# A change to a kernel

A Trainium2 kernel in raw Bass. Each change is traced through the code before it is run; then its result is given, and at the end why.

## The inputs

From the reference program:

~~~python
kernel_name = 'mk_adaln_ffn_d1_seqx_r2_e0f863'
~~~

The reference program's inputs, by name, type and shape:

~~~text
x: float32 [16, 512, 512]
itok_B_0_2: int32 [16]
L0_cond_W1: float32 [512, 128]
L0_cond_b1: float32 [128]
L0_cond_v: float32 [128]
L0_ffn_ln_gamma: float32 [512]
L0_ffn_ln_beta: float32 [512]
L0_ffn_fc1_q: int32 [512, 2048]
L0_ffn_fc1_scales: float32 [4, 2048]
L0_ffn_fc1_bias: float32 [2048]
L0_ffn_fc2_q: int32 [2048, 512]
L0_ffn_fc2_scales: float32 [16, 512]
L0_ffn_fc2_bias: float32 [512]
~~~

## The kernel

This version passes the check below. Parts that the changes do not touch are left out, as marked.

~~~python
from contextlib import ExitStack
import concourse.bass as bass
from concourse import mybir
ALU = mybir.AluOpType
ACT = mybir.ActivationFunctionType
AX_X = mybir.AxisListType.X
F32 = mybir.dt.float32
F32R = mybir.dt.float32r
I32 = mybir.dt.int32
P = 128
Q = 32
NEG = -1e30
EPS = 1e-5
def build(nc, x, itok, cond_w, cond_b, cond_v, gamma, beta, fc1_q, fc1_s, fc1_b, fc2_q, fc2_s, fc2_b, out):
    B, S, D = x.shape
    F = fc1_q.shape[1]
    NJ = S // P
    ND = D // P
# ... lines 19 to 25 stand in the diff
    POOL_CONSTS = 7
    HALF = S // 2
    DVE_CONSTS = 16
    A_FIRST, A_STEPS = 41, 47
    with ExitStack() as ctx:
        def sb(name, shape, dt=F32):
            return ctx.enter_context(nc.sbuf_tensor(name, shape, dt))
# ... lines 33 to 45 stand in the diff
        hT_lo = sb("hT_lo", [P, ND, S], F32R)
        xt = [sb(f"x{p}", [P, NJ, D]) for p in range(2)]
        scratch = sb("scratch", [P, NJ * SLOT])
        with ExitStack() as early:
            x_cols = [early.enter_context(nc.sbuf_tensor(f"x_cols{s}", [P, S], F32)) for s in range(ND)]
        xs_hi = [sb(f"xs_hi{i}", [P, D], F32R) for i in range(2)]
        xs_lo = [sb(f"xs_lo{i}", [P, D], F32R) for i in range(2)]
        with ExitStack() as shared:
            h_cols = shared.enter_context(nc.sbuf_tensor("h_cols", [P, NJ * ND, P], F32))
        h_f = [h_cols[:, i * NJ:(i + 1) * NJ, :].rearrange("p j n -> p (j n)") for i in range(2)]
# ... lines 56 to 60 left out
        y_f = [sb(f"y_f{i}", [P, S]) for i in range(2)]
        y_hi = [sb(f"y_hi{i}", [P, S], F32R) for i in range(2)]
        y_lo = [sb(f"y_lo{i}", [P, S], F32R) for i in range(2)]
# ... lines 64 to 73 left out
        ones = sb("ones", [P, Q])
        vec_rows = sb("vec_rows", [NROWS, P])
        vec_cols = sb("vec_cols", [P, NROWS])
        gam = vec_cols[:, 0:ND]
        bet = vec_cols[:, ND:2 * ND]
# ... lines 79 to 84 stand in the diff
        is1 = sb("is1", [P, B])
        row_i = sb("row_i", [P, NJ], I32)
        blk_i = sb("blk_i", [P, NJ], I32)
        blk_d = sb("blk_d", [P, NJ])
        part_i = sb("part_i", [P, 2], I32)
# ... lines 90 to 104 left out
        s_col = small()
        e_arg = small()
        m_sel = small()
        m_col = sb("m_col", [P, 1])
# ... lines 109 to 120 left out
        p_f = scratch[:, 2 * S:3 * S]
        c_f = scratch[:, 3 * S + Q:4 * S + Q]
        pooled = [scratch[:, J * D:(J + 1) * D] for J in range(NJ)]
        xt_rows = [scratch[:, s * S:(s + 1) * S] for s in range(ND)]
        wc_f = scratch[:, S:S + ND * P]
        def by_block(ap):
            return ap.rearrange("p (j n) -> p j n", j=NJ)
        def f32(ap):
            return ap.bitcast(F32)
        def bank(name):
            return ctx.enter_context(nc.psum_tensor(name, [P, 512], F32))
        z_ps = [bank(f"z_ps{r}") for r in range(NJ)]
        y_ps = [bank(f"y_ps{i}") for i in range(2)]
        a_ps = [bank(f"a_ps{i}") for i in range(2)]
        wc_in = sem("wc_in")
        rows_in = sem("rows_in")
        rows_tr = sem("rows_tr")
        cols_ready = sem("cols_ready")
# ... lines 139 to 149 left out
        w1_in = [sem(f"w1_in{g}") for g in range(ND)]
        w2_in = [sem(f"w2_in{g}") for g in range(ND)]
        w1_unit = {k0: sem(f"w1_unit{k0}") for k0, _ in UNITS1}
        w2_unit = {k0: sem(f"w2_unit{k0}") for k0, _ in UNITS2}
# ... lines 154 to 157 left out
        h_turned = sem("h_turned")
# ... lines 159 to 167 left out
        args_ready = sem("args_ready")
        exp_done = sem("exp_done")
# ... lines 170 to 173 left out
        xs_used = sem("xs_used")
# ... lines 175 to 184 left out
        bias_added = sem("bias_added")
        h_ready = sem("h_ready")
        h_tr = sem("h_tr")
# ... lines 188 to 243 stand in the diff
            return isinstance(b, int) and b == B - 1
        def xs_buffers(a, n):
            if is_first(a) and n >= 2:
                return y_hi[n - 2][:], y_lo[n - 2][:]
            return xs_hi[n % 2][:], xs_lo[n % 2][:]
        def first_xt(J):
            cols = slice(J * P, (J + 1) * P)
            return z_ps[J][:].rearrange("p (s n) -> p s n", s=ND), hT_hi[:, :, cols], hT_lo[:, :, cols]
        def xt_buffers(a, s):
            hi, lo = ((part_hi, part_lo), (coef, u_rows))[s % 2]
# ... lines 254 to 260 stand in the diff
        block = ctx.enter_context(nc.Block())
        @block.sync
        def _(sp):
            x_dram = x.rearrange("b (j p) d -> (b j) p d", p=P)
            out_dram = out.rearrange("b (j p) d -> (b j) p d", p=P)
            def load_x(a, p, blocks):
                for J in blocks:
                    sp.dma_start(xt[p][:, J, :], x_dram[bass.ds(a * NJ + J, 1), :, :].rearrange("a p d -> p (a d)")).then_inc(x_in[p][J], 16)
            x_split = x.rearrange("b (i q) d -> b q i d", q=Q)
            def load_columns(a):
                for s in range(ND):
                    for j in range(P // Q):
                        cols = slice(s * P + j * Q, s * P + (j + 1) * Q)
                        sp.dma_start(x_cols[s][j * Q:(j + 1) * Q, :].rearrange("q (i d) -> q i d", d=Q),
                                     x_split[bass.ds(a, 1), :, :, cols].rearrange("a q i d -> q (a i) d")).then_inc(cols_in[s], 16)
# ... lines 276 to 286 stand in the diff
                sp.dma_start(s2[:, rows, :], fc2_s[rows, :].rearrange("(o k) d -> o k d", o=1).to_broadcast([P, NG, D])).then_inc(w2_in[g], 16)
            load_x(0, 0, range(2))
            sp.dma_start(wc_f.rearrange("p (c a) -> p c a", c=ND), cond_w.rearrange("(c p) a -> p c a", p=P)).then_inc(wc_in, 16)
            sp.dma_start(tok_i[:], itok.rearrange("(o d) -> o d", o=1).to_broadcast([P, B])).then_inc(tok_in, 16)
# ... lines 291 to 293 left out
            sp.dma_start(b2h[:], fc2_b.rearrange("(o d) -> o d", o=1).to_broadcast([P, D])).then_inc(bias_in, 16)
            load_w1(1)
            load_x(1, 1, range(NJ))
            load_w2(1)
# ... lines 298 to 303 stand in the diff
                rows = scratch[:, 0:NJ * D].rearrange("p (n d) -> p n d", d=P)
                sp.wait_ge(h_ready, a * NJ + NJ)
                for i in range(P // Q):
                    for j in range(P // Q):
# ... lines 308 to 317 stand in the diff
                    sp.wait_ge(stored[J], b * 16)
                    sp.dma_start(xt[p][:, J, :], x_dram[bass.ds((b + 1) * NJ + J, 1), :, :].rearrange("a p d -> p (a d)")).then_inc(x_in[p][J], 16)
            turn(1, 0)
            turn(2, 1)
            with sp.Fori(1, B // 2 - 1) as i:
                turn(i * 2 + 1, 0)
# ... lines 324 to 331 left out
        def _(pool):
            done = [0]
            def link(ins):
                done[0] += 1
                ins.then_inc(pool_const, 1)
                pool.wait_ge(pool_const, done[0])
# ... lines 338 to 388 left out
            for n in range(NJ):
                hi, lo = xs_buffers(0, n)
                pool.wait_ge(xs_hi_done, n + 1)
                g.tensor_tensor(lo, xt[0][:, n, :], f32(hi), ALU.subtract).then_inc(xs_ready, 1)
# ... lines 393 to 395 left out
            with pool.Fori(0, B // 2 - 1) as i:
                stage_a(i * 2 + 1, 1)
                stage_a(i * 2 + 2, 0)
            stage_a(B - 1, 1)
        @block.scalar
        def _(act):
# ... lines 402 to 407 stand in the diff
                if is_first(a):
                    act.wait_ge(xt_tr, s + 1)
                else:
# ... lines 411 to 413 left out
                whole, hi, _ = xt_buffers(a, s)
                copy(hi, whole).then_inc(xt_hi, 1)
            def tanh(a, n):
                if is_first(a):
                    cols = slice(n * HALF, (n + 1) * HALF)
                    act.wait_ge(cols_ready, 1)
                    act.wait_ge(at_done, 2 * (n + 1))
                    nc.scalar.activation(th[:, cols], (a_ps[1], y_ps[1])[n][:, cols], ACT.Tanh, bias=b1c).then_inc((tanh_half, tanh_done)[n], 1)
                else:
                    act.wait_ge(at_done, a * NJ + NJ)
                    nc.scalar.activation(th, a_ps[1][:], ACT.Tanh, bias=b1c).then_inc(tanh_done, 1)
            def xs_hi_part(a, n):
                act.wait_ge(x_in[0][n], 16)
                copy(xs_buffers(a, n)[0], xt[0][:, n, :]).then_inc(xs_hi_done, 1)
            def scores(a, _):
                act.wait_ge(sc_mm, a + 1)
                copy(sc_row, a_ps[0][:]).then_inc(sc_ready, 1)
            def exp_e(a, _):
# ... lines 432 to 444 stand in the diff
            def first_coef(a, _):
                act.wait_ge(exp_done, 6)
                copy(coef[:], c_f).then_inc(coef_hi, 1)
            def u_hi_part(a, _):
                act.wait_ge(u_done, a + 1)
                copy(u_rows[:], a_ps[0][:]).then_inc(u_hi, 1)
            def pool_rows(a, J):
# ... lines 452 to 454 left out
                nc.scalar.activation(pooled[J], a_ps[J % 2][:], ACT.Copy, scale=c_row[:, J:J + 1]).then_inc(pooled_done, 1)
            def h_scaled(a, c):
                act.wait_ge(h_tr, a * ND + (c + 1))
                if c >= 2:
                    act.wait_ge(hT_done, a * ND + (c - 1))
                src = z_ps[c] if is_first(a) else a_ps[c % 2]
                nc.scalar.activation(h_f[c % 2], src[:], ACT.Identity, bias=bet[:, c:c + 1],
# ... lines 462 to 526 stand in the diff
            done = [0]
            def link(ins):
                done[0] += 1
                ins.then_inc(dve_const, 1)
                dve.wait_ge(dve_const, done[0])
            link(v.memset(e_all[:], 0.0))
# ... lines 533 to 548 left out
            def split_wc():
# ... lines 550 to 552 left out
                v.tensor_tensor(wc_flat[1], wc_f, f32(wc_flat[0]), ALU.subtract).then_inc(cond_ready, 1)
            def sum_identities():
                link(v.tensor_reduce(ident_q[:], ident[:].rearrange("p (q n) -> p n q", n=Q), AX_X, ALU.add))
            def vector_columns():
                dve.wait_ge(rows_tr, 1)
# ... lines 558 to 563 stand in the diff
                def count(self, ins):
                    self.n += 1
                    ins.then_inc(dve_step, 1)
                def wait(self):
                    dve.wait_ge(dve_step, self.base + self.n)
                def __call__(self, ins):
                    self.count(ins)
                    self.wait()
# ... lines 572 to 576 left out
            def xt_lo_part(a, s, p, ch):
                dve.wait_ge(xt_hi, a * NJ + (s + 1))
                whole, hi, lo = xt_buffers(a, s)
                v.tensor_tensor(lo, whole, f32(hi), ALU.subtract).then_inc(xt_ready, 1)
            def split_x(a, n, p, ch):
                hi, lo = xs_buffers(a, n)
# ... lines 583 to 667 left out
            def normalise(a, _, p, ch):
                for J in range(NJ):
                    dve.wait_ge(res_added, a * NJ + (J + 1))
                    v.tensor_scalar(pooled[J], pooled[J], mv[:, J, 0:1], rstd[1][:, J:J + 1], ALU.subtract,
                                    ALU.mult).then_inc(h_ready, 1)
            def turn_h(a, c, p, ch):
# ... lines 674 to 685 stand in the diff
            steps = {"TURNH": turn_h, "SPLITH": split_h, "TURN": turn_columns, "XT": xt_lo_part, "PAR": params, "SCAN": scans, "COLS": columns, "ROWMAX": row_max,
# ... lines 687 to 708 stand in the diff
                    dve.wait_ge(fc2_done, b * NF + (k - 1))
                if not is_first(b):
# ... lines 711 to 743 stand in the diff
                    weights[name](n)
                elif name == "COLUMNS":
                    vector_columns()
                elif name == "WC":
# ... lines 748 to 767 stand in the diff
            def keep_busy(n):
                for _ in range(n):
                    mm(z_ps[0][:], wc_hi[:, 0, :], wc_hi[:].rearrange("p c a -> p (c a)"), start=True, stop=True)
            def keep_busy_early(n):
                zeros = e_all[:].rearrange("p j q -> p (j q)")
                for _ in range(n):
                    mm(y_ps[0][:, 0:P], zeros, zeros, start=True, stop=True)
            def transpose_first_x(J):
                pe.wait_ge(x_in[0][J], 16)
                for s in range(ND):
# ... lines 778 to 784 stand in the diff
                o = (a_ps[1], y_ps[1])[n][:, cols]
                pe.wait_ge((cond_ready, cols_ready)[n], 1)
                pe.wait_ge(xt_ready, 2 * (n + 1))
                for s in range(ND):
                    mm(o, wc_hi[:, s, :], hT_hi[:, s, cols], start=(s == 0), stop=False)
                    mm(o, wc_hi[:, s, :], hT_lo[:, s, cols], start=False, stop=False)
                    last = mm(o, wc_lo[:, s, :], hT_hi[:, s, cols], start=False, stop=(s == ND - 1))
                last.then_inc(at_done, 2)
            def scores_first(n):
                cols = slice(n * HALF, (n + 1) * HALF)
# ... lines 795 to 797 left out
                last = mm(a_ps[0][:, cols], v_bc[:], th[:, cols], start=True, stop=True)
                if n == 1:
                    last.then_inc(sc_mm, 1)
            def score_columns():
                for J in range(NJ):
                    last = mm(y_ps[0][:, 2 * J:2 * J + 2], th[:, J * P:(J + 1) * P], v_bc[:, 0:2], start=True, stop=True)
# ... lines 804 to 838 left out
            def pool_block(a, J, p):
# ... lines 840 to 848 left out
                hi, lo = xs_buffers(a, J)
# ... lines 850 to 854 left out
                mm(o, coef[:, cols], u_rows[:], start=False, stop=True).then_inc(pz_done, 1)
            def transpose_first_h(J):
                pe.wait_ge(h_ready, J + 1)
                for c in range(ND):
                    last = nc.tensor.transpose(z_ps[c][:, J * P:(J + 1) * P], pooled[J][:, c * P:(c + 1) * P], ident[:])
                    if J == NJ - 1:
                        last.then_inc(h_tr, 1)
            def transpose_h(a, c):
                if c == 0:
                    pe.wait_ge(h_ready, a * NJ + NJ)
                if c >= 2:
                    pe.wait_ge(h_affine, a * ND + (c - 1))
# ... lines 867 to 942 stand in the diff
            transpose_first_x(0)
            transpose_first_x(1)
            transpose_rows()
# ... lines 946 to 956 left out
            for name, n in PE_FIRST:
                if name == "DSUM":
# ... lines 959 to 961 left out
                    for arguments in (1, 2):
                        pe.wait_ge(args_ready, arguments)
# ... lines 964 to 967 left out
                keep_busy(4)
            pe.wait_ge(dve_step, 38)
            keep_busy(3)
# ... lines 971 to 983 stand in the diff
def kernel(**inputs):
    import numpy as _np
    import concourse.bacc as _bacc
# ... lines 987 to 994 left out
    shape = arrays["in_x_dram"].shape
# ... lines 996 to 999 left out
~~~

## The check

Each version is built for the chip and then run in the instruction-level simulator with its race detector on. The run must end, and the outputs must be finite and agree with the reference within bounds. A version can fail by a data race, a semaphore race, a deadlock, NaN or inf, wrong values, a read of memory that it has not written, or a refusal by the build. The simulator fills memory that was never written with NaN and refuses most reads of bytes that still belong to an earlier tile. The race detector takes semaphore waits and drains, with what follows from them, as order. Queue order serves between TensorE's matmuls and transposes, except in the row-tile case below; on another engine it does not order a compute instruction's write after an earlier compute instruction's read, whatever the distance. It also counts as data races, when nothing orders them, two engines on one PSUM bank and 32-partition quadrant, reads included; two matmuls from different row tiles of one tiling mode into one bank and quadrant; and two Pool instructions in which different Q7 cores both read or both write the same 16 partitions, the cores being counted from each operand's start partition. A wait on an engine's compute instruction covers its earlier compute instructions. Most reads of SBUF or PSUM bytes last written under another tensor's name are refused, padding included.

## Change 1, to the kernel above

~~~diff
--- before.py
+++ after.py
@@ -19,7 +19,11 @@
     NF = F // P
     UNITS1 = ((0, 2), (2, 3), (3, 4), (4, 6), (6, 8), (8, 10), (10, 12), (12, 16))
     UNITS2 = ((0, 1), (1, 2), (2, 4), (4, 6), (6, 8), (8, 10), (10, 12), (12, 16))
-    NROWS = 2 * ND + NF + 2
+    NROWS = 2 * ND + NF + 2 + ND * NF
+    NG = NF // ND
+    NH = NF // 2
+    SLOTS = 2 * NF
+    PARTS = 2 * (ND - 1) * NH
     assert tuple(cond_w.shape) == (D, P)
     assert S == 512 and D == 512 and NJ == 4 and ND == 4 and NF == 16 and B % 2 == 0
     SLOT = 544
@@ -33,13 +37,14 @@
         def sem(name):
             return ctx.enter_context(nc.semaphore(name))
         with ExitStack() as raw:
-            q1, s1, q2, s2 = (raw.enter_context(nc.sbuf_tensor(name, shape, dt)) for name, shape, dt in (
-                ("fc1_codes", [P, ND, F], I32), ("fc1_scaled", [P, ND, F], F32),
+            q1, q2, s2 = (raw.enter_context(nc.sbuf_tensor(name, shape, dt)) for name, shape, dt in (
+                ("fc1_codes", [P, ND, F], I32),
                 ("fc2_codes", [P, NF, D], I32), ("fc2_scaled", [P, NF, D], F32)))
-        w1_hi = sb("w1_hi", [P, ND, F], F32R)
-        w1_lo = sb("w1_lo", [P, ND, F], F32R)
+        w1 = sb("w1", [P, ND, F], F32R)
         w2_hi = sb("w2_hi", [P, NF, D], F32R)
         w2_lo = sb("w2_lo", [P, NF, D], F32R)
+        e1 = [sb(f"e1_{i}", [P, ND, NG * P]) for i in range(2)]
+        h_rows = sb("h_rows", [P, ND, S])
         wc_hi = sb("wc_hi", [P, ND, P], F32R)
         wc_lo = sb("wc_lo", [P, ND, P], F32R)
         hT_hi = sb("hT_hi", [P, ND, S], F32R)
@@ -79,6 +84,10 @@
         b1 = vec_cols[:, 2 * ND:2 * ND + NF]
         v_col = vec_cols[:, 2 * ND + NF:2 * ND + NF + 1]
         b1c = vec_cols[:, 2 * ND + NF + 1:2 * ND + NF + 2]
+        s1_col = vec_cols[:, 2 * ND + NF + 2:NROWS]
+        mant = sb("mant", [P, ND * NF])
+        inv_mant = sb("inv_mant", [P, ND * NF])
+        ratio = sb("ratio", [P, (ND - 1) * NF])
         tok_i = sb("tok_i", [P, B], I32)
         tok = sb("tok", [P, B])
         is0 = sb("is0", [P, B])
@@ -188,56 +197,61 @@
         h_affine = sem("h_affine")
         hT_hi_done = sem("hT_hi_done")
         hT_done = sem("hT_done")
+        part_done = sem("part_done")
+        scaled = sem("scaled")
+        ratio_ready = sem("ratio_ready")
         fc1_done = sem("fc1_done")
         silu_done = sem("silu_done")
         yhi_done = sem("yhi_done")
         split_done = sem("split_done")
         fc2_done = sem("fc2_done")
         final_done = sem("final_done")
-        last_rows = sem("last_rows")
-        LAST = 2 * NF - 4
-        PE_PLAN = {7: [("AT", 0)], 8: [("AT", 1)], 9: [("AT", 2)], 10: [("AT", 3)], 11: [("SC", 0)], 17: [("USUM", 0), ("U", 0)], 19: [("DSUM", 0)],
-                   21: [("PZ", 0)], 22: [("PZ", 1)], 23: [("PZ", 2)], 24: [("PZ", 3)]}
-        ACT_PLAN = {6: [("XT", 0)], 7: [("XT", 1)], 8: [("XT", 2)], 9: [("XT", 3)], 10: [("TANH", 0)],
-                    11: [("SC", 0)], 15: [("EXPE", 0), ("EXP", 0)], 17: [("U", 0)], 21: [("PZ", 0)], 22: [("PZ", 1)],
-                    23: [("PZ", 2)], 24: [("PZ", 3)]}
-        DVE_PLAN = {5: [("TURN", 0)], 6: [("TURN", 1), ("XT", 0)], 7: [("TURN", 2), ("XT", 1)],
-                    8: [("TURN", 3), ("XT", 2)], 9: [("XT", 3)], 10: [("PAR", 0)],
-                    11: [("SCAN", 0)], 12: [("COLS", 0)], 13: [("ROWMAX", 0)], 14: [("ARGS", 0)], 15: [("XS", 0)],
-                    16: [("PC", 0)], 17: [("USUM", 0)], 18: [("U", 0), ("XS", 1)], 19: [("DSUM", 0)],
-                    21: [("LN", 0), ("XS", 2)], 22: [("LN", 1), ("XS", 3)], 23: [("LN", 2)], 24: [("LN", 3)],
-                    25: [("RSTD", 0)], 26: [("H", 0)]}
+        z_rows = sem("z_rows")
+        PE_PLAN = {-2: [("AT", 0)], -1: [("AT", 1)], 0: [("AT", 2)], 1: [("AT", 3)], 2: [("SC", 0)],
+                   9: [("USUM", 0), ("U", 0)], 11: [("DSUM", 0)], 13: [("PZ", 0)], 14: [("PZ", 1)], 15: [("PZ", 2)],
+                   16: [("PZ", 3)]}
+        ACT_PLAN = {-4: [("XT", 0)], -3: [("XT", 1)], -1: [("XT", 2)], 0: [("XT", 3)], 1: [("TANH", 0)], 2: [("SC", 0)],
+                    7: [("EXPE", 0), ("EXP", 0)], 8: [("EXP", 1)], 9: [("EXP", 2)], 10: [("U", 0)], 13: [("PZ", 0)],
+                    14: [("PZ", 1)], 15: [("PZ", 2)], 16: [("PZ", 3)]}
+        DVE_PLAN = {-4: [("TURN", 0), ("TURN", 1)], -3: [("XT", 0), ("TURN", 2)], -2: [("XT", 1), ("TURN", 3)],
+                    -1: [("XT", 2)], 0: [("XT", 3)], 1: [("PAR", 0)], 3: [("SCAN", 0)], 4: [("COLS", 0)],
+                    5: [("ROWMAX", 0)], 6: [("ARGS", 0)], 7: [("XS", 0)], 10: [("PC", 0), ("USUM", 0)],
+                    11: [("U", 0), ("XS", 1)], 12: [("DSUM", 0)], 14: [("LN", 0), ("XS", 2)],
+                    15: [("LN", 1), ("XS", 3)], 16: [("LN", 2)], 17: [("LN", 3)], 18: [("RSTD", 0)], 19: [("H", 0)]}
+        PE_TURN = {24: [("TH", 0), ("TH", 1)], 25: [("TH", 2)], 26: [("TH", 3)]}
+        ACT_TURN = {24: [("HF", 0)], 25: [("HF", 1)], 26: [("HF", 2)], 27: [("HF", 3)]}
+        DVE_TURN = {25: [("SPLITH", 0)], 26: [("SPLITH", 1)], 27: [("SPLITH", 2)], 28: [("SPLITH", 3)]}
+        ACT_MOVED = {25: [("AFFINE", 0), ("AFFINE", 1)], 26: [("AFFINE", 2), ("AFFINE", 3)]}
+        DVE_MOVED = {24: [("TURNH", 0), ("TURNH", 1), ("TURNH", 2), ("TURNH", 3)], 26: [("SPLITH", 0), ("SPLITH", 1)],
+                     27: [("SPLITH", 2)], 28: [("SPLITH", 3)]}
+        DELAY = 4
         PE_FIRST = [("USUM", 0), ("U", 0), ("DSUM", 0), ("PZ", 0), ("PZ", 1), ("PZ", 2), ("PZ", 3)]
         ACT_FIRST = [("XT", 0), ("XT", 1), ("XT", 2), ("XT", 3), ("XSH", 0), ("TANH", 0), ("XSH", 1), ("TANH", 1),
                      ("XSH", 2), ("XSH", 3), ("EXPE", 0), ("USUM", 0), ("U", 0), ("EXP", 0), ("COEF", 0), ("PZ", 0),
-                     ("PZ", 1), ("PZ", 2), ("PZ", 3), ("W1", 0), ("W1", 2)]
+                     ("PZ", 1), ("PZ", 2), ("PZ", 3)]
         DVE_FIRST = [("XT", 0), ("WC", 0), ("XT", 1), ("XT", 2), ("XT", 3), ("COLUMNS", 0), ("PAR", 0), ("IDQ", 0),
                      ("SCAN", 0), ("COLS", 0), ("ROWMAX", 0), ("ARGS", 0), ("U", 0), ("PC", 0), ("DSUM", 0),
-                     ("D1", 0), ("LN", 0), ("LN", 1), ("D1", 2), ("LN", 2), ("LN", 3), ("RSTD", 0), ("H", 0), ("L1", 0)]
-        DVE_LATE = {0: [("D1", 3), ("D2", 1), ("L1", 3)], 1: [("L2", 1), ("D1", 4)], 2: [("L1", 4), ("D2", 2)],
-                    3: [("L2", 2)], 4: [("D1", 6)], 5: [("D2", 4), ("L1", 6)], 6: [("L2", 4), ("D1", 8)],
-                    7: [("D2", 6), ("L1", 8)], 8: [("L2", 6)], 9: [("D1", 10)], 10: [("D2", 8), ("L1", 10)],
-                    11: [("L2", 8)], 14: [("D2", 10)], 15: [("D1", 12), ("L2", 10)], 16: [("D2", 12)], 17: [("L1", 12)],
-                    19: [("L2", 12)]}
-        ACT_LATE = {0: [("W1", 3)], 1: [("W2", 1), ("W1", 4)], 2: [("W2", 2)], 4: [("W1", 6)], 5: [("W2", 4)],
-                    6: [("W1", 8)], 7: [("W2", 6)], 9: [("W1", 10)], 10: [("W2", 8)], 14: [("W2", 10)],
-                    16: [("W1", 12)], 17: [("W2", 12)]}
-        PE_STEADY = {1: [("AT", 0)], 2: [("AT", 1)], 3: [("AT", 2)], 4: [("AT", 3)], 5: [("SC", 0)],
-                     11: [("USUM", 0), ("U", 0)], 13: [("DSUM", 0)], 15: [("PZ", 0)], 16: [("PZ", 1)],
-                     17: [("PZ", 2)], 18: [("PZ", 3)]}
-        ACT_STEADY = {0: [("XT", 0)], 1: [("XT", 1)], 2: [("XT", 2)], 3: [("XT", 3)], 4: [("TANH", 0)], 5: [("SC", 0)],
-                      9: [("EXPE", 0), ("EXP", 0)], 11: [("U", 0)], 15: [("PZ", 0)], 16: [("PZ", 1)], 17: [("PZ", 2)],
-                      18: [("PZ", 3)], 26: [("AFFINE", 0), ("AFFINE", 1), ("AFFINE", 2), ("AFFINE", 3)]}
-        DVE_STEADY = {0: [("TURN", 0), ("TURN", 1), ("XT", 0)], 1: [("TURN", 2), ("XT", 1)], 2: [("TURN", 3), ("XT", 2)],
-                      3: [("XT", 3)], 4: [("PAR", 0)], 5: [("SCAN", 0)], 6: [("COLS", 0)], 7: [("ROWMAX", 0)],
-                      8: [("ARGS", 0)], 9: [("XS", 0)], 10: [("PC", 0)], 11: [("USUM", 0)], 12: [("U", 0), ("XS", 1)],
-                      13: [("DSUM", 0)], 15: [("LN", 0), ("XS", 2)], 16: [("LN", 1), ("XS", 3)], 17: [("LN", 2)],
-                      18: [("LN", 3)], 19: [("RSTD", 0)], 20: [("H", 0)],
-                      26: [("TURNH", 0), ("TURNH", 1), ("TURNH", 2), ("TURNH", 3)], 27: [("SPLITH", 0), ("SPLITH", 1)]}
+                     ("D1", 0), ("LN", 0), ("LN", 1), ("D1", 2), ("LN", 2), ("LN", 3), ("RATIO", 0), ("RSTD", 0), ("H", 0)]
+        DVE_LATE = {0: [("L2", 1), ("D1", 4)], 1: [("D2", 2)], 3: [("L2", 2)], 4: [("D2", 4)], 5: [("D1", 6)], 6: [("L2", 4)],
+                    8: [("D2", 6)], 9: [("D1", 8)], 10: [("L2", 6)], 12: [("D2", 8)], 13: [("D1", 10)], 14: [("L2", 8)],
+                    16: [("D2", 10)], 17: [("D1", 12)], 18: [("L2", 10)], 19: [("D2", 12)], 22: [("L2", 12)]}
+        ACT_LATE = {2: [("W2", 2)], 5: [("W2", 4)], 9: [("W2", 6)], 13: [("W2", 8)], 17: [("W2", 10)], 20: [("W2", 12)]}
         def by_pe(a):
             return isinstance(a, int) and a <= 1
-        def plan(b, early, steady):
-            return early if isinstance(b, int) and b == 0 else steady
+        def cond_steps(b, i, steps, turn, moved):
+            first = isinstance(b, int) and b == 0
+            out = []
+            if not (isinstance(b, int) and b == B - 1):
+                out += [(1, name, n) for name, n in steps.get(i - DELAY if first else i, []) if first or i >= 0]
+                out += [(1, name, n) for name, n in (turn if first else moved).get(i, [])]
+            if not (isinstance(b, int) and b >= B - 2):
+                out += [(2, name, n) for name, n in steps.get(i - SLOTS, [])]
+            return out
+        def fc1_slot(i):
+            g, c = divmod(i + 5, ND)
+            return g // NH, 2 * (g % NH), c
+        def part_count(b, k, c):
+            return b * PARTS + (k // 2) * 2 * (ND - 1) + c * 2 + k % 2 + 1
         def is_first(a):
             return isinstance(a, int) and a == 0
         def is_last(b):
@@ -254,7 +268,9 @@
             return first_xt(s) if is_first(a) else (xt_rows[s], hi[:], lo[:])
         def w1_views(k0):
             cols = slice(k0 * P, dict(UNITS1)[k0] * P)
-            return tuple(t[:, :, cols] for t in (q1, s1, w1_hi, w1_lo))
+            g = k0 // NG
+            part = slice((k0 - g * NG) * P, (dict(UNITS1)[k0] - g * NG) * P)
+            return q1[:, :, cols], e1[g % 2][:, :, part], w1[:, :, cols]
         def w2_views(k0):
             part = slice(k0, dict(UNITS2)[k0])
             return tuple(t[:, part, :] for t in (q2, s2, w2_hi, w2_lo))
@@ -276,11 +292,10 @@
             def store(b, p, J):
                 sp.wait_ge(final_done, b * NJ + (J + 1))
                 sp.dma_start(out_dram[bass.ds(b * NJ + J, 1), :, :].rearrange("a p d -> p (a d)"), xt[p][:, J, :]).then_inc(stored[J], 16)
-            NG = NF // ND
             def load_w1(g):
                 cols = slice(g * NG * P, (g + 1) * NG * P)
                 sp.dma_start(q1[:, :, cols], fc1_q[:, cols].rearrange("(c p) f -> p c f", p=P)).then_inc(w1_in[g], 16)
-                sp.dma_start(s1[:, :, cols], fc1_s[:, cols].rearrange("(o k) f -> o k f", o=1).to_broadcast([P, ND, NG * P])).then_inc(w1_in[g], 16)
+                sp.dma_start(e1[g % 2][:], fc1_s[:, cols].rearrange("(o k) f -> o k f", o=1).to_broadcast([P, ND, NG * P])).then_inc(w1_in[g], 16)
             def load_w2(g):
                 rows = slice(g * NG, (g + 1) * NG)
                 sp.dma_start(q2[:, rows, :], fc2_q[g * NG * P:(g + 1) * NG * P, :].rearrange("(k p) d -> p k d", p=P)).then_inc(w2_in[g], 16)
@@ -298,6 +313,9 @@
             sp.wait_ge(xs_used, NJ)
             load_columns(1)
             for g in range(2, ND):
+                for k0 in w1_unit:
+                    if k0 // NG == g - 2:
+                        sp.wait_ge(w1_unit[k0], 2)
                 load_w1(g)
                 load_w2(g)
             def move_h(a):
@@ -308,10 +326,10 @@
                         piece = slice(j * Q, (j + 1) * Q)
                         sp.dma_start(h_cols[piece, :, i * Q:(i + 1) * Q], rows[i * Q:(i + 1) * Q, :, piece]).then_inc(h_moved, 16)
             def turn(b, p):
+                sp.wait_ge(xs_used, (b + 1) * NJ)
+                load_columns(b + 1)
                 if not by_pe(b):
                     move_h(b)
-                sp.wait_ge(xs_used, (b + 1) * NJ)
-                load_columns(b + 1)
                 for J in range(NJ):
                     store(b - 1, p, J)
                 for J in range(NJ):
@@ -402,6 +420,7 @@
             rows = [(gamma, 0, ND), (beta, ND, ND), (fc1_b, 2 * ND, NF), (cond_v, 2 * ND + NF, 1), (cond_b, 2 * ND + NF + 1, 1)]
             for vector, r0, n in rows:
                 act.dma_start(vec_rows[r0:r0 + n, :], vector.rearrange("(c p) -> c p", p=P)).then_inc(rows_in, 16)
+            act.dma_start(vec_rows[2 * ND + NF + 2:NROWS, :], fc1_s.rearrange("c (k p) -> (c k) p", p=P)).then_inc(rows_in, 16)
             def copy(o, i):
                 return nc.scalar.activation(o, i, ACT.Copy)
             def xt_hi_part(a, s):
@@ -432,13 +451,15 @@
                 act.wait_ge(earg_ready, a + 1)
                 nc.scalar.activation(e_all[:, :, 0:3], e_arg[:].rearrange("p (j o) -> p j o", o=1).to_broadcast([P, NJ, 3]),
                                      ACT.Exp).then_inc(exp_done, 1)
-            def exps(a, _):
+            def exps(a, n):
                 act.wait_ge(args_ready, a * 2 + 1)
-                for J in range(NJ):
-                    blk = p_f[:, J * P:(J + 1) * P]
-                    nc.scalar.activation(blk, blk, ACT.Exp, bias=s_col[:, J:J + 1]).then_inc(exp_done, 1)
-                act.wait_ge(args_ready, a * 2 + 2)
-                nc.scalar.activation(c_f, c_f, ACT.Exp, bias=m_col[:, 0:1]).then_inc(exp_done, 1)
+                for J in range(NJ) if is_first(a) else (2 * n, 2 * n + 1):
+                    if J < NJ:
+                        blk = p_f[:, J * P:(J + 1) * P]
+                        nc.scalar.activation(blk, blk, ACT.Exp, bias=s_col[:, J:J + 1]).then_inc(exp_done, 1)
+                if is_first(a) or n == 2:
+                    act.wait_ge(args_ready, a * 2 + 2)
+                    nc.scalar.activation(c_f, c_f, ACT.Exp, bias=m_col[:, 0:1]).then_inc(exp_done, 1)
             def first_usum(a, _):
                 act.wait_ge(usum_done, 1)
                 nc.scalar.activation(u_sums[:], a_ps[1][:, 0:1].to_broadcast([P, Q]), ACT.Copy, scale=row_kind[:, 3:4]).then_inc(usum_ready, 1)
@@ -462,65 +483,75 @@
                                      scale=gam[:, c:c + 1]).then_inc(h_affine, 1)
             def h_scaled_rows(a, c):
                 act.wait_ge(h_turned, (a - 2) * ND + (c + 1))
-                nc.scalar.activation(xt_rows[c], xt_rows[c], ACT.Identity, bias=bet[:, c:c + 1],
+                nc.scalar.activation(h_rows[:, c, :], h_rows[:, c, :], ACT.Identity, bias=bet[:, c:c + 1],
                                      scale=gam[:, c:c + 1]).then_inc(h_affine, 1)
-            steps = {"AFFINE": h_scaled_rows, "XT": xt_hi_part, "TANH": tanh, "XSH": xs_hi_part, "SC": scores, "EXPE": exp_e, "EXP": exps,
+            steps = {"AFFINE": h_scaled_rows, "HF": h_scaled, "XT": xt_hi_part, "TANH": tanh, "XSH": xs_hi_part, "SC": scores, "EXPE": exp_e, "EXP": exps,
                      "USUM": first_usum, "COEF": first_coef, "U": u_hi_part, "PZ": pool_rows}
             def silu(b, k):
                 act.wait_ge(fc1_done, b * NF + (k + 1))
                 if k >= 2 or not is_first(b):
                     act.wait_ge(split_done, b * NF + (k - 1))
-                nc.scalar.activation(y_f[k % 2][:], y_ps[k % 2][:], ACT.Silu, bias=b1[:, k:k + 1]).then_inc(silu_done, 1)
+                nc.scalar.activation(y_f[k % 2][:], y_ps[k % 2][:], ACT.Silu, bias=b1[:, k:k + 1],
+                                     scale=mant[:, (ND - 1) * NF + k:(ND - 1) * NF + k + 1]).then_inc(silu_done, 1)
+            def rescale(b, k, c):
+                act.wait_ge(part_done, part_count(b, k, c))
+                nc.scalar.activation(y_ps[k % 2][:], y_ps[k % 2][:], ACT.Copy, scale=ratio[:, c * NF + k:c * NF + k + 1]).then_inc(scaled, 1)
             def y_hi_part(k):
                 act.wait_ge(silu_done, k + 1)
                 if k >= 2:
                     act.wait_ge(fc2_done, k - 1)
                 copy(y_hi[k % 2][:], y_f[k % 2][:]).then_inc(yhi_done, 1)
-            def w1_hi_part(k0):
-                _, wf, hi, _ = w1_views(k0)
-                act.wait_ge(w1_unit[k0], 1)
-                copy(hi, wf).then_inc(w1_unit[k0], 1)
             def w2_hi_part(k0):
                 _, wf, hi, _ = w2_views(k0)
                 act.wait_ge(w2_unit[k0], 1)
                 nc.scalar.activation(hi, wf, ACT.Copy, scale=0.5).then_inc(w2_unit[k0], 1)
-            weights = {"W1": w1_hi_part, "W2": w2_hi_part}
-            def ffn(b, with_a, first=False):
-                silu(b, 0)
-                if first:
-                    y_hi_part(0)
-                    w2_hi_part(0)
-                silu(b, 1)
-                for h in range(LAST):
-                    if h % 2 == 0:
-                        if first:
-                            y_hi_part(h // 2 + 1)
-                        silu(b, h // 2 + 2)
-                    if first:
-                        for name, k0 in ACT_LATE.get(h, []):
+            weights = {"W2": w2_hi_part}
+            def ffn(b):
+                for i in range(SLOTS):
+                    ahead, k, c = fc1_slot(i)
+                    if not (ahead and is_last(b)):
+                        for t in (k, k + 1):
+                            if c < ND - 1:
+                                rescale(b + ahead, t, c)
+                            else:
+                                silu(b + ahead, t)
+                    if is_first(b) and i % 4 == 0:
+                        y_hi_part(i // 2 + 1)
+                    if is_first(b) and i % 4 == 3 and i < SLOTS - 1:
+                        y_hi_part((i + 1) // 2)
+                    for ahead, name, n in cond_steps(b, i, ACT_PLAN, ACT_TURN, ACT_MOVED):
+                        steps[name](b + ahead, n)
+                    if is_first(b):
+                        for name, k0 in ACT_LATE.get(i, []):
                             weights[name](k0)
-                    if with_a:
-                        for name, n in plan(b, ACT_PLAN, ACT_STEADY).get(h, []):
-                            steps[name](b + 1, n)
-                if first:
-                    y_hi_part(NF - 1)
-                if with_a and by_pe(b + 1):
-                    for c in range(ND):
-                        h_scaled(b + 1, c)
             for name, n in ACT_FIRST:
                 if name in weights:
                     weights[name](n)
                 else:
                     steps[name](0, n)
-            for c in range(ND):
+            for c in range(3):
                 h_scaled(0, c)
-            ffn(0, True, True)
-            ffn(1, True)
+            act.wait_ge(ratio_ready, 1)
+            for t in (0, 1):
+                rescale(0, t, 0)
+            h_scaled(0, 3)
+            for c in (1, 2):
+                for t in (0, 1):
+                    rescale(0, t, c)
+            for t in (0, 1):
+                silu(0, t)
+            y_hi_part(0)
+            for k0 in (0, 1):
+                w2_hi_part(k0)
+            for t in (2, 3):
+                rescale(0, t, 0)
+            ffn(0)
+            ffn(1)
             with act.Fori(1, B // 2 - 1) as i:
-                ffn(i * 2, True)
-                ffn(i * 2 + 1, True)
-            ffn(B - 2, True)
-            ffn(B - 1, False)
+                ffn(i * 2)
+                ffn(i * 2 + 1)
+            ffn(B - 2)
+            ffn(B - 1)
         @block.vector
         def _(dve):
             v = nc.vector
@@ -558,6 +589,13 @@
                 v.tensor_copy(vec_cols[:], y_ps[1][:, 0:NROWS]).then_inc(cols_ready, 1)
                 dve.wait_ge(cols_ready, 1)
                 v.tensor_copy(v_bc[:], v_col.to_broadcast([P, P])).then_inc(v_ready, 1)
+            def scale_ratios():
+                dve.wait_ge(cols_ready, 1)
+                bits = mant[:].bitcast(I32)
+                link(v.tensor_scalar(bits, s1_col.bitcast(I32), 9, 9, ALU.logical_shift_left, ALU.logical_shift_right))
+                link(v.tensor_tensor(bits, bits, ones[:, 0:1].bitcast(I32).to_broadcast([P, ND * NF]), ALU.bitwise_or))
+                link(v.reciprocal(inv_mant[:], mant[:]))
+                v.tensor_tensor(ratio[:], mant[:, 0:(ND - 1) * NF], inv_mant[:, NF:ND * NF], ALU.mult).then_inc(ratio_ready, 1)
             class Chain:
                 def __init__(self, a):
                     self.base, self.n = 0 if is_first(a) else a * A_STEPS - (A_STEPS - A_FIRST), 0
@@ -674,12 +712,15 @@
                 if c == 0:
                     dve.wait_ge(h_moved, (a - 1) * 256)
                 chunk = h_cols[:].rearrange("p (j c) n -> p j c n", j=NJ)[:, :, c, :]
-                v.transpose(by_block(xt_rows[c]), chunk).then_inc(h_turned, 1)
+                v.transpose(by_block(h_rows[:, c, :]), chunk).then_inc(h_turned, 1)
             def split_h(a, c, p=None, ch=None):
                 dve.wait_ge(h_affine, a * ND + (c + 1))
-                if c == 0 and not is_first(a):
-                    dve.wait_ge(fc1_done, a * NF)
-                f = h_f[c % 2] if by_pe(a) else xt_rows[c]
+                if not is_first(a):
+                    if c < ND - 1:
+                        dve.wait_ge(part_done, part_count(a - 1, NF - 1, c))
+                    else:
+                        dve.wait_ge(fc1_done, a * NF)
+                f = h_f[c % 2] if by_pe(a) else h_rows[:, c, :]
                 v.tensor_copy(hT_hi[:, c, :], f).then_inc(hT_hi_done, 1)
                 dve.wait_ge(hT_hi_done, a * ND + (c + 1))
                 v.tensor_tensor(hT_lo[:, c, :], f, f32(hT_hi[:, c, :]), ALU.subtract).then_inc(hT_done, 1)
@@ -687,22 +728,21 @@
                      "ARGS": exp_args, "PC": split_pc, "USUM": move_usum, "DSUM": row_scale,
                      "XS": split_x, "U": split_u, "LN": row_stats, "RSTD": row_rstd, "H": normalise}
             def w1_values(k0):
-                q, sc, _, _ = w1_views(k0)
-                dve.wait_ge(w1_in[k0 // ND], 32)
-                v.scalar_tensor_tensor(sc, q, -128.0, sc, ALU.add, ALU.mult).then_inc(w1_unit[k0], 1)
+                q, e, w = w1_views(k0)
+                bits = e.bitcast(I32)
+                dve.wait_ge(w1_in[k0 // NG], 32)
+                v.tensor_scalar(bits, bits, 23, 23, ALU.logical_shift_right, ALU.logical_shift_left).then_inc(w1_unit[k0], 1)
+                dve.wait_ge(w1_unit[k0], 1)
+                v.scalar_tensor_tensor(w, q, -128.0, e, ALU.add, ALU.mult).then_inc(w1_unit[k0], 1)
             def w2_values(k0):
                 q, sc, _, _ = w2_views(k0)
                 dve.wait_ge(w2_in[k0 // ND], 32)
                 v.scalar_tensor_tensor(sc, q, -128.0, sc, ALU.add, ALU.mult).then_inc(w2_unit[k0], 1)
-            def w1_lo_part(k0):
-                _, wf, hi, lo = w1_views(k0)
-                dve.wait_ge(w1_unit[k0], 2)
-                v.tensor_tensor(lo, wf, f32(hi), ALU.subtract).then_inc(w1_unit[k0], 1)
             def w2_lo_part(k0):
                 _, wf, hi, lo = w2_views(k0)
                 dve.wait_ge(w2_unit[k0], 2)
                 v.scalar_tensor_tensor(lo, wf, 0.5, f32(hi), ALU.mult, ALU.subtract).then_inc(w2_unit[k0], 1)
-            weights = {"D1": w1_values, "D2": w2_values, "L1": w1_lo_part, "L2": w2_lo_part}
+            weights = {"D1": w1_values, "D2": w2_values, "L2": w2_lo_part}
             def split_y(b, k):
                 dve.wait_ge(silu_done, b * NF + (k + 1))
                 if k >= 2 or not is_first(b):
@@ -711,33 +751,35 @@
                     v.tensor_copy(y_hi[k % 2][:], y_f[k % 2][:]).then_inc(yhi_done, 1)
                 dve.wait_ge(yhi_done, b * NF + (k + 1))
                 v.tensor_tensor(y_lo[k % 2][:], y_f[k % 2][:], f32(y_hi[k % 2][:]), ALU.subtract).then_inc(split_done, 1)
-            def finish(b, p):
+            def finish(b, p, r):
+                if r < NJ - 1:
+                    dve.wait_ge(z_rows, b * (NJ - 1) + (r + 1))
+                else:
+                    dve.wait_ge(fc2_done, b * NF + NF)
+                dve.wait_ge(bias_added, b * NJ + (r + 1))
+                v.tensor_tensor(xt[p][:, r, :], z_ps[r][:], xt[p][:, r, :], ALU.add).then_inc(final_done, 1)
+            def ffn(b, p):
+                chains = {1: Chain(b + 1), 2: Chain(b + 2)}
+                for i in range(SLOTS):
+                    if i % 4 == 0:
+                        split_y(b, i // 2 + 1)
+                    if i % 4 == 3 and i < SLOTS - 1:
+                        split_y(b, (i + 1) // 2)
+                    if i == SLOTS - 1:
+                        if not is_last(b):
+                            split_y(b + 1, 0)
+                        finish(b, p, 0)
+                        finish(b, p, 1)
+                    for ahead, name, n in cond_steps(b, i, DVE_PLAN, DVE_TURN, DVE_MOVED):
+                        steps[name](b + ahead, n, p if ahead == 2 else 1 - p, chains[ahead])
+                    if is_first(b):
+                        for name, k0 in DVE_LATE.get(i, []):
+                            weights[name](k0)
+                finish(b, p, 2)
+                finish(b, p, 3)
+                assert chains[2].n == 0
                 if not is_last(b):
-                    dve.wait_ge(fc2_done, b * NF + NF)
-                for r in range(NJ):
-                    if is_last(b):
-                        dve.wait_ge(last_rows, r + 1)
-                    dve.wait_ge(bias_added, b * NJ + (r + 1))
-                    v.tensor_tensor(xt[p][:, r, :], z_ps[r][:], xt[p][:, r, :], ALU.add).then_inc(final_done, 1)
-            def ffn(b, p, with_a, first=False):
-                ch = Chain(b + 1)
-                split_y(b, 0)
-                if first:
-                    w2_lo_part(0)
-                for h in range(LAST + 1):
-                    if h % 2 == 0:
-                        split_y(b, h // 2 + 1)
-                    if first:
-                        for name, k0 in DVE_LATE.get(h, []):
-                            weights[name](k0)
-                    if with_a:
-                        for name, n in plan(b, DVE_PLAN, DVE_STEADY).get(h, []):
-                            steps[name](b + 1, n, 1 - p, ch)
-                if with_a:
-                    assert ch.n == A_STEPS, ch.n
-                    for c in range(0 if by_pe(b + 1) else 2, ND):
-                        split_h(b + 1, c)
-                finish(b, p)
+                    assert chains[1].n == A_STEPS, chains[1].n
             ch = Chain(0)
             for name, n in DVE_FIRST:
                 if name in weights:
@@ -748,20 +790,25 @@
                     split_wc()
                 elif name == "IDQ":
                     sum_identities()
+                elif name == "RATIO":
+                    scale_ratios()
                 else:
                     steps[name](0, n, 0, ch)
             assert ch.n == A_FIRST, ch.n
             for c in range(ND):
                 split_h(0, c)
-            w1_lo_part(2)
+            w1_values(3)
             w2_values(0)
-            ffn(0, 0, True, True)
-            ffn(1, 1, True)
+            w2_values(1)
+            split_y(0, 0)
+            w2_lo_part(0)
+            ffn(0, 0)
+            ffn(1, 1)
             with dve.Fori(1, B // 2 - 1) as i:
-                ffn(i * 2, 0, True)
-                ffn(i * 2 + 1, 1, True)
-            ffn(B - 2, 0, True)
-            ffn(B - 1, 1, False)
+                ffn(i * 2, 0)
+                ffn(i * 2 + 1, 1)
+            ffn(B - 2, 0)
+            ffn(B - 1, 1)
         @block.tensor
         def _(pe):
             mm = nc.tensor.matmul
@@ -778,7 +825,7 @@
                     last = nc.tensor.transpose(z_ps[J][:, s * P:(s + 1) * P], xt[0][:, J, s * P:(s + 1) * P], ident[:])
                 last.then_inc(xt_tr, 1)
             def transpose_rows():
-                pe.wait_ge(rows_in, 16 * 5)
+                pe.wait_ge(rows_in, 16 * 6)
                 nc.tensor.transpose(y_ps[1][:, 0:NROWS], vec_rows[:], ident[0:NROWS, 0:NROWS]).then_inc(rows_tr, 1)
             def project_first(n):
                 cols = slice(n * HALF, (n + 1) * HALF)
@@ -867,76 +914,61 @@
                 for J in range(NJ):
                     last = nc.tensor.transpose(a_ps[c % 2][:, J * P:(J + 1) * P], pooled[J][:, c * P:(c + 1) * P], ident[:])
                 last.then_inc(h_tr, 1)
+            def turn_h(a, c, p):
+                transpose_h(a, c)
             steps = {"AT": project, "SC": scores, "U": u_sum, "USUM": e_sums, "DSUM": p_sums,
-                     "PZ": pool_block}
-            def fc1(b, k):
-                if k >= 2 or not is_first(b):
-                    pe.wait_ge(silu_done, b * NF + (k - 1))
-                if is_first(b) and k in w1_unit:
-                    pe.wait_ge(w1_unit[k], 3)
-                o, cols = y_ps[k % 2][:], slice(k * P, (k + 1) * P)
+                     "PZ": pool_block, "TH": turn_h}
+            def fc1(b, k, c):
+                if c == 0:
+                    if k >= 2 or not is_first(b):
+                        pe.wait_ge(silu_done, b * NF + (k - 1))
+                    if is_first(b) and k in w1_unit:
+                        pe.wait_ge(w1_unit[k], 2)
+                else:
+                    pe.wait_ge(scaled, part_count(b, k, c - 1))
+                if k == 0:
+                    pe.wait_ge(hT_done, b * ND + (c + 1))
+                o, w = y_ps[k % 2][:], w1[:, c, k * P:(k + 1) * P]
+                mm(o, w, hT_hi[:, c, :], start=(c == 0), stop=False, skip_group_check=True)
+                last = mm(o, w, hT_lo[:, c, :], start=False, stop=True, skip_group_check=True)
+                last.then_inc(part_done if c < ND - 1 else fc1_done, 1)
+            def fc1_first_pair():
+                pe.wait_ge(w1_unit[0], 2)
                 for c in range(ND):
-                    if k == 0:
-                        pe.wait_ge(hT_done, b * ND + (c + 1))
-                    mm(o, w1_hi[:, c, cols], hT_hi[:, c, :], start=(c == 0), stop=False)
-                    mm(o, w1_hi[:, c, cols], hT_lo[:, c, :], start=False, stop=False)
-                    last = mm(o, w1_lo[:, c, cols], hT_hi[:, c, :], start=False, stop=(c == ND - 1))
-                last.then_inc(fc1_done, 1)
-            def fc1_first_pair():
-                pe.wait_ge(w1_unit[0], 3)
-                for c in range(ND):
-                    hi, lo = hT_hi[:, c, :], hT_lo[:, c, :]
-                    cols = [slice(k * P, (k + 1) * P) for k in range(2)]
                     pe.wait_ge(hT_hi_done, c + 1)
-                    mm(y_ps[0][:], w1_hi[:, c, cols[0]], hi, start=(c == 0), stop=False)
-                    mm(y_ps[0][:], w1_lo[:, c, cols[0]], hi, start=False, stop=False)
-                    if c < ND - 1:
-                        mm(y_ps[1][:], w1_hi[:, c, cols[1]], hi, start=(c == 0), stop=False)
-                        mm(y_ps[1][:], w1_lo[:, c, cols[1]], hi, start=False, stop=False)
-                        pe.wait_ge(hT_done, c + 1)
-                        mm(y_ps[0][:], w1_hi[:, c, cols[0]], lo, start=False, stop=False)
-                        mm(y_ps[1][:], w1_hi[:, c, cols[1]], lo, start=False, stop=False)
-                    else:
-                        pe.wait_ge(hT_done, c + 1)
-                        mm(y_ps[0][:], w1_hi[:, c, cols[0]], lo, start=False, stop=True).then_inc(fc1_done, 1)
-                        mm(y_ps[1][:], w1_hi[:, c, cols[1]], hi, start=False, stop=False)
-                        mm(y_ps[1][:], w1_lo[:, c, cols[1]], hi, start=False, stop=False)
-                        mm(y_ps[1][:], w1_hi[:, c, cols[1]], lo, start=False, stop=True).then_inc(fc1_done, 1)
-            def fc2(b, k):
-                if is_first(b) and k in w2_unit:
-                    pe.wait_ge(w2_unit[k], 3)
-                pe.wait_ge(split_done, b * NF + (k + 1))
+                    for k in range(2):
+                        if c > 0:
+                            pe.wait_ge(scaled, part_count(0, k, c - 1))
+                        mm(y_ps[k][:], w1[:, c, k * P:(k + 1) * P], hT_hi[:, c, :], start=(c == 0), stop=False, skip_group_check=True)
+                    pe.wait_ge(hT_done, c + 1)
+                    for k in range(2):
+                        last = mm(y_ps[k][:], w1[:, c, k * P:(k + 1) * P], hT_lo[:, c, :], start=False, stop=True, skip_group_check=True)
+                        last.then_inc(part_done if c < ND - 1 else fc1_done, 1)
+            def fc2(b, k, r):
+                if r == 0:
+                    if is_first(b) and k in w2_unit:
+                        pe.wait_ge(w2_unit[k], 3)
+                    pe.wait_ge(split_done, b * NF + (k + 1))
                 if k == 0 and not is_first(b):
-                    pe.wait_ge(final_done, b * NJ)
-                for r in range(NJ):
-                    rows = slice(r * P, (r + 1) * P)
-                    mm(z_ps[r][:], y_hi[k % 2][:, rows], w2_hi[:, k, :], start=(k == 0), stop=False)
-                    mm(z_ps[r][:], y_hi[k % 2][:, rows], w2_lo[:, k, :], start=False, stop=False)
-                    last = mm(z_ps[r][:], y_lo[k % 2][:, rows], w2_hi[:, k, :], start=False, stop=(k == NF - 1))
-                    if is_last(b) and k == NF - 1:
-                        last.then_inc(last_rows, 1)
-                if not (is_last(b) and k == NF - 1):
+                    pe.wait_ge(final_done, (b - 1) * NJ + (r + 1))
+                rows = slice(r * P, (r + 1) * P)
+                mm(z_ps[r][:], y_hi[k % 2][:, rows], w2_hi[:, k, :], start=(k == 0), stop=False)
+                mm(z_ps[r][:], y_hi[k % 2][:, rows], w2_lo[:, k, :], start=False, stop=False)
+                last = mm(z_ps[r][:], y_lo[k % 2][:, rows], w2_hi[:, k, :], start=False, stop=(k == NF - 1))
+                if r == NJ - 1:
                     last.then_inc(fc2_done, 1)
-            def ffn(b, p, with_a):
-                for h in range(LAST):
-                    if h % 2 == 0:
-                        fc1(b, h // 2 + 2)
-                    else:
-                        fc2(b, h // 2)
-                    if with_a:
-                        for name, n in plan(b, PE_PLAN, PE_STEADY).get(h, []):
-                            steps[name](b + 1, n, 1 - p)
-                if with_a and by_pe(b + 1):
-                    transpose_h(b + 1, 0)
-                    transpose_h(b + 1, 1)
-                fc2(b, NF - 2)
-                if with_a and by_pe(b + 1):
-                    transpose_h(b + 1, 2)
-                    transpose_h(b + 1, 3)
-                fc2(b, NF - 1)
-                if with_a:
-                    fc1(b + 1, 0)
-                    fc1(b + 1, 1)
+                elif k == NF - 1:
+                    last.then_inc(z_rows, 1)
+            def ffn(b, p):
+                for i in range(SLOTS):
+                    ahead, k, c = fc1_slot(i)
+                    if not (ahead and is_last(b)):
+                        fc1(b + ahead, k, c)
+                        fc1(b + ahead, k + 1, c)
+                    for ahead, name, n in cond_steps(b, i, PE_PLAN, PE_TURN, {}):
+                        steps[name](b + ahead, n, p if ahead == 2 else 1 - p)
+                    for r in (2 * (i % 2), 2 * (i % 2) + 1):
+                        fc2(b, i // 2, r)
             pe.wait_ge(dve_const, 1)
             keep_busy_early(5)
             pe.wait_ge(pool_const, 4)
@@ -971,13 +1003,15 @@
             for J in range(NJ):
                 transpose_first_h(J)
             fc1_first_pair()
-            ffn(0, 0, True)
-            ffn(1, 1, True)
+            for k in (2, 3):
+                fc1(0, k, 0)
+            ffn(0, 0)
+            ffn(1, 1)
             with pe.Fori(1, B // 2 - 1) as i:
-                ffn(i * 2, 0, True)
-                ffn(i * 2 + 1, 1, True)
-            ffn(B - 2, 0, True)
-            ffn(B - 1, 1, False)
+                ffn(i * 2, 0)
+                ffn(i * 2 + 1, 1)
+            ffn(B - 2, 0)
+            ffn(B - 1, 1)
 _INS = ['x', 'itok_B_0_2', 'L0_cond_W1', 'L0_cond_b1', 'L0_cond_v', 'L0_ffn_ln_gamma', 'L0_ffn_ln_beta',
         'L0_ffn_fc1_q', 'L0_ffn_fc1_scales', 'L0_ffn_fc1_bias', 'L0_ffn_fc2_q', 'L0_ffn_fc2_scales',
         'L0_ffn_fc2_bias']
~~~

### Trace

1. The diff, hunk by hunk.
 - NROWS goes from 26 to 90; NG, NH=8, SLOTS=32 and PARTS=48 are added.
 - `s1` and `w1_lo` are gone; `e1[0..1]`, `h_rows`, `mant`, `inv_mant`, `ratio` are new.
 - New semaphores are `part_done`, `scaled`, `ratio_ready`, `z_rows`; `last_rows` is gone. All plans are rewritten, with steps of block b+2 in the last four slots.
 - `w1_views` and `load_w1` use `e1[g % 2]`, and sync waits before reloading it. `turn` issues `load_columns` before `move_h`.
 - ACT: a sixth row DMA, split `exps`, `rescale` in place in `y_ps`, `silu` with scale `mant`.
 - DVE: `scale_ratios`, new `w1_values`, `turn_h` and `split_h` on `h_rows`, `finish` by row.
 - PE: `fc1(b,k,c)` by chunk, `fc2(b,k,r)` by row.

2. Space and overlays. The `raw` stack closes before `w1` is taken. Per partition, q1, q2, s2 take 32 KiB each, and w1, w2_hi, w2_lo take the same three ranges in that order. `e1` (16 KiB) and `h_rows` (8 KiB) follow. The sum is 120 KiB against 128 before; the small tensors add under 1 KiB. Does `w` overwriting `q` read a wrong name? `v.scalar_tensor_tensor(w, q, -128.0, e, ...)` reads and writes the same elements in place, by unit columns only. Closed.

3. Arithmetic. `e` keeps sign and exponent (shift 23 right, 23 left), so (q-128)·2^e has few bits and one F32R part is exact. `mant` is 9 left, 9 right, OR 1.0; the Trainium skill's page on DVE scalar operands says shifts and OR are exact on the 32-bit lane in raw-bit mode. Rows "c (k p) -> (c k) p" give column c*16+k, matching `ratio[:, c*NF+k]` = mant_c/mant_{c+1}. The nest ((P0·r0+P1)·r1+P2)·r2+P3, times mant_3, equals the wanted sum. Each link waits before the next read. The write of `ones` stands in left-out lines.

4. Does accumulation onto ACT-written PSUM hold? c=0 uses start=True over all 512 columns, which sets the bits. ACT does not change them, and the Trainium skill's PSUM page says a matmul without first_mm then accumulates onto engine-written data. No other start=True touches `y_ps[k%2]` before `silu`: the next is fc1(k+2,0), behind `silu_done`.

5. Counts for `part_done` and `scaled`. The first pair gives part_done 1,2 (c=0), 3,4, 5,6; fc1(0,2,0) gives 7, and part_count(0,2,0)=6+1=7. ACT runs rescale in the same order: 6 for the pair, then 7,8. Slot 0: divmod(5,4)=(1,1) → k=2,c=1. Slot 26: 31 → k=14,c=3. Slot 27: 32 → next block, k=0,c=0. Slot 31: 36 → k=2,c=0. The next block's slot 0 continues at c=1. The last index of a block is 42+4+1+1=48=PARTS. PE waits `scaled` for c-1 before touching the bank, and ACT waits `part_done`, so no bank is shared.

6. Start-up cycle? ACT does h_scaled 0..2, waits `ratio_ready` (RATIO precedes H), then rescale c=0 (needs hT_done 1), then h_scaled 3 (needs hT_done 2, from split_h(0,1)). PE's c=3 needs hT_done 4. fc1(0,3,0) needs w1_unit[3]≥2, from `w1_values(3)`, which stands behind split_h(0,3) on DVE and so needs of PE's fc1 only the first pair's c=0, issued before fc1(0,3,0). No cycle.

7. Weight units. D1 4 at slot 0 for use at 3; 6 at 5 for 7; 8 at 9 for 11; 10 at 13 for 15; 12 at 17 for 19. W2 units: L2 at 3,6,10,14,18,22 for use at 4,8,12,16,20,24. Sync reloads e1[0] after units 0,2,3 reach 2, and e1[1] after units 4,6 (DVE slot 5). D1 8 needs only group 2, and D1 12 only group 3. The reload is ordered after the last read.

8. y buffers. split_y runs at slot 0:1, 3:2, 4:3, ..., 27:14, 28:15, 31: block b+1, 0. The last waits fc2_done b*16+15, met at PE slot 29. silu 14,15 at slot 26 need splits 12 and 13 (slots 23, 24). silu(b+1,1) at slot 30 needs split 15 (slot 28). In block 0, `y_hi_part` follows the same slots and waits fc2_done k-1: k=15 needs 14, met at slot 27.

9. hT overwrite. `split_h(a,c)` waits part_count(a-1,15,c), PE slots 23..25, or fc1_done a*16 at slot 26 for c=3. It runs at 25..28, and PE's fc1(a,0,c) runs at 27..30. With PE transposes: HF 2 at slot 26 needs SPLITH 0 (25); TH 2 at slot 25 needs HF 0 (24); HF 3 at 27 needs SPLITH 1 (26). No cycle.

10. Does the early TURN of block b+2 hit live scratch? For moved blocks TURNH waits `h_moved` of all 16 DMAs (256) at slot 24, and TURN comes at 28 on the same DVE stream; `h_rows` now holds h apart. For a=1, SPLITH 3 waits h_affine 8, behind h_tr 8, before TURN in slot 28. `h_cols` is read by TURNH or SPLITH before TURN; ACT's XT presumably waits on that TURN in lines 411-413, left out. DVE rewrites `h_rows` a block later; between lie waits on silu_done, which follow fc1_done and hT_done.

11. `x_cols` occupies the xs buffers. load_columns(b+1) waits xs_used (b+1)*4; the PZ steps end at slot 16 (20 in block 0), and TURN comes at 28, while XS follows at slot 7 of the next block. Moving it before `move_h` removes the hang that slot 28 might otherwise risk and makes no new wait.

12. PE at slot 9 runs U while DVE's USUM is at slot 10. Can that lock? DVE slots up to 10 need silu(5) from slot 6, fc2_done for k=3 from slot 7, and ACT's EXP 2 at slot 9, whose rescale needs only PE's slot 9 fc1, issued before U. Block 0 at slot 13 needs fc2 k=5 (slot 11). It closes even if U waits for USUM.

13. Finish. z_rows grows 3 per block and row r<3 waits b*3+r+1; row 3 waits fc2_done b*16+16. fc2(b+1,0,r) waits final_done b*4+r+1, so each z bank is read first. The negative DVE steps (TURN, XT) should leave chains[2].n at 0; `xt_lo_part` shows no use of ch, and `turn_columns` is left out.

14. Row loads: six DMAs, wait 96, transpose of 90 rows into 90 columns of one bank. Legal; PE waits cols_ready before y_ps[1] is reused.

15. No fault found. The riskiest new access is ACT's in-place rescale of `y_ps` inside an open sum, closed by `pe.wait_ge(scaled, part_count(b, k, c - 1))` with the bits set at c=0. What remains open is in left-out lines (the writer of `ones`, the waits in the step bodies). The forecast is a pass.

Verdict before the run: it passes the check (chance of passing: 82 in 100).

### Result

The version passed the check. It also gave the right result on a Trainium2 chip.

## Why change 1 passed

A near version deadlocked:

~~~text
DeadlockException: Deadlock detected!
simulate(): machine quiescent with 33 timeline(s) still parked — deadlock:
  core 0 I-1034: parked on SemWait { wait: SyncWait { sync_type: semaphore, id: 188, ant_name: Some("hT_done"), wait_mode: sem_ge_imm, wait_value: Some(5), wait_reg: None }, receive_overhead_ns: 8 }
  core 0 I-119: parked on SemWait { wait: SyncWait { sync_type: semaphore, id: 197, ant_name: Some("final_done"), wait_mode: sem_ge_imm, wait_value: Some(1), wait_reg: None }, receive_overhead_ns: 0 }
[cut]
~~~

From that version to this one:

~~~diff
--- before.py
+++ after.py
@@ -221,5 +221,5 @@
         PE_TURN = {24: [("TH", 0), ("TH", 1)], 25: [("TH", 2)], 26: [("TH", 3)]}
         ACT_TURN = {24: [("HF", 0)], 25: [("HF", 1)], 26: [("HF", 2)], 27: [("HF", 3)]}
-        DVE_TURN = {27: [("SPLITH", 0), ("SPLITH", 1)], 28: [("SPLITH", 2), ("SPLITH", 3)]}
+        DVE_TURN = {25: [("SPLITH", 0)], 26: [("SPLITH", 1)], 27: [("SPLITH", 2)], 28: [("SPLITH", 3)]}
         ACT_MOVED = {25: [("AFFINE", 0), ("AFFINE", 1)], 26: [("AFFINE", 2), ("AFFINE", 3)]}
         DVE_MOVED = {24: [("TURNH", 0), ("TURNH", 1), ("TURNH", 2), ("TURNH", 3)], 26: [("SPLITH", 0), ("SPLITH", 1)],
~~~

The easiest place to break is block 0's handover to block 1. In ACT slot 26, HF 2 (`h_scaled(1, 2)`) waits `hT_done` ≥ 1·4+1 = 5, which only `split_h(1, 0)` supplies. ACT issues `y_hi_part(14)` in slot 27, behind HF 2. In block 0, DVE leaves that copy to ACT, so its slot-27 `split_y(0, 14)` waits `yhi_done` ≥ 15.

The near version put SPLITH 0 in slot 27, and `ffn` calls `split_y` before the `cond_steps`. So HF 2 waits for SPLITH 0, SPLITH 0 stands behind `split_y(0, 14)`, and that waits for `y_hi_part(14)` behind HF 2. The message shows the wait `hT_done` 5 without naming its engine; PE's `fc1(1, 0, 0)` in slot 27 waits for the same count, and both hang on SPLITH 0. `final_done` 1 is the store of block 0, a consequence. The DVE's own wait is in the cut part, so that link is read from the code.

`25: [("SPLITH", 0)], 26: [("SPLITH", 1)]` breaks the cycle: those slots hold no `split_y`. SPLITH 0 needs `part_done` 44 (PE slot 23) and HF 0 (ACT slot 24). SPLITH 1 needs 46 (PE slot 24) and HF 1 (slot 25). The deciding rule is from the code: each engine's stream stops at an unmet wait, and `yhi_done` has ACT as its source in block 0.

The trace in hindsight. The forecast was right. Step 9 decided it: "HF 2 at slot 26 needs SPLITH 0 (25)" is the edge that matters. It closed "No cycle" without joining it to step 8's `y_hi_part` slots, the other half of the near version's cycle.

Step 11 is false in "removes the hang that slot 28 might otherwise risk". `move_h(b)` waits for `h_ready`, whose normalise step is in slot 19 of the block before (block 1, whose step is in slot 23, has no `move_h`), so neither order waits on slot 28.

Step 10 guesses at left-out lines ("presumably"), as does step 13 on `turn_columns`; step 3 leaves the writer of `ones` open. The simulator pass settles these for the checker, and the chip run gave the right result.

To carry over. When steps are placed in per-engine slot tables, follow each cross-engine wait together with everything queued before it on both engines, including fixed work such as `split_y` and block-0-only work such as `y_hi_part`.
